# A change to a kernel

A Trainium2 kernel in raw Bass. Each change is traced through the code before it is run; then its result is given, and at the end why.

## The inputs

From the reference program:

~~~python
kernel_name = 'mk_seq_postln_d2_jaxref_r8_d93e1b'
~~~

The reference program's inputs, by name, type and shape:

~~~text
L0_attn_hidden_states: float32 [4, 256, 256]
L0_attn_Wq_a: float32 [256, 192]
L0_attn_q_norm_w: float32 [192]
L0_attn_Wq_b: float32 [192, 3072]
L0_attn_Wk_rope: float32 [256, 64]
L0_attn_Wkv_a: float32 [256, 64]
L0_attn_kv_norm_w: float32 [64]
L0_attn_Wkv_b: float32 [64, 4096]
L0_attn_Wo: float32 [2048, 256]
L0_ffn_gate_w: float32 [16, 256]
L0_ffn_gate_up_proj: float32 [16, 256, 256]
L0_ffn_down_proj: float32 [16, 128, 256]
L1_attn_Wq: float32 [256, 2048]
L1_attn_Wk: float32 [256, 512]
L1_attn_Wv: float32 [256, 512]
L1_attn_Wo: float32 [2048, 256]
L1_attn_bo: float32 [256]
L1_ffn_weight: float32 [256, 256]
L1_ffn_bias: float32 [256]
~~~

## The kernel

This version passes the check below. Parts that the changes do not touch are left out, as marked.

~~~python
from contextlib import ExitStack
import numpy as np
import concourse.bass as bass
from concourse import mybir
F32 = mybir.dt.float32
F32R = mybir.dt.float32r
BF16 = mybir.dt.bfloat16
ALU = mybir.AluOpType
ACT = mybir.ActivationFunctionType
AX_X = mybir.AxisListType.X
P = 128
B, T, D = 4, 256, 256
NT = B * T // P
KD = D // P
H = 16
PAIRS = H // 2
NOPE, ROPE, DV = 128, 64, 128
QL, KVL = 192, 64
QR = QL - P
DQ = 128
G = 4
# ... lines 22 to 30 stand in the diff
        inv = (np.float32(1.0) / np.float32(10000.0) ** (np.arange(0, dim, 2, dtype=np.float32) / np.float32(dim)))
        return (pos[:, None] * inv.astype(np.float32)[None, :]).astype(np.float32)
    a0, a1 = angles(ROPE), angles(DQ)
    c0, s0, c1, s1 = (f(a).astype(np.float32) for a in (a0, a1) for f in (np.cos, np.sin))
    one, zero = np.ones((T, KVL), np.float32), np.zeros((T, KVL), np.float32)
    rope_cos = np.stack([np.concatenate([one, c0, c0], 1).T, np.concatenate([c1, c1], 1).T], 1)
    rope_sin = np.stack([np.concatenate([zero, -s0, s0], 1).T, np.concatenate([-s1, s1], 1).T], 1)
    key_cos = np.concatenate([c0, c0], 1).reshape(T // P, P, ROPE).transpose(1, 0, 2)
    key_sin = np.concatenate([-s0, s0], 1).reshape(T // P, P, ROPE).transpose(1, 0, 2)
    later = np.where(np.arange(P)[None, :] > np.arange(P)[:, None], np.float32(NEG), np.float32(0))
    mask = np.concatenate([later, later], 1)
    maskT = np.concatenate([later.T, later.T], 1)
# ... lines 43 to 60 left out
def raw(ap):
    return ap.bitcast(F32)
# ... lines 63 to 65 left out
def build(nc, a, out, ctx):
    def sb(name, shape, dt=F32, stack=ctx):
        return stack.enter_context(nc.sbuf_tensor(name, shape, dt))
    def sem(name):
        return ctx.enter_context(nc.semaphore(name))
    def sems(prefix, names):
        return dict(**{n: sem(f"{prefix}_{n}") for n in names.split()})
    x_tok = sb("x_tok", [P, NT, D])
    ident = sb("ident", [P, P])
    ident_bf = sb("ident_bf", [P, P], BF16)
    maskT = sb("maskT", [P, 2 * P])
    mask_bf = sb("mask_bf", [P, 2 * P], BF16)
    rope_cos = sb("rope_cos", [P, 2, T])
    rope_sin = sb("rope_sin", [P, 2, T])
    bo_rows = sb("bo_rows", [P, D])
    bias_rows = sb("bias_rows", [P, D])
# ... lines 82 to 85 left out
    square_sum = sb("square_sum", [P, 2, NT])
    var_eps = sb("var_eps", [P, 2, NT])
# ... lines 88 to 93 stand in the diff
    xT_lo = sb("xT_lo", [P, KD, B * T], F32R)
    w_hi = sb("w_hi", [P, 2, 512], F32R)
    w_lo = sb("w_lo", [P, 2, 512], F32R)
    q_sum = sb("q_sum", [P, 2, 2 * T])
    qT = sb("qT", [P, 2, B * T])
    swapped = sb("swapped", [P, 2, 2 * T])
    row_max = sb("row_max", [P, 2, 4])
    neg_max = sb("neg_max", [P, 2, 4])
    row_sum = sb("row_sum", [P, 2, 4])
    inv_sum = sb("inv_sum", [P, 2, 4])
    bank = ctx.enter_context(nc.psum_tensor("bank", [P, 8, 512], F32))
# ... lines 105 to 119 left out
    wq_full = sb("wq_full", [P, KD, H * P])
    wo_full = sb("wo_full", [P, H, D])
    keysT = sb("keysT", [P, G, B * T])
    probs = sb("probs", [P, 2, 2, 3 * P])
    probsT = sb("probsT", [P, 2, 2, 3 * P])
    with ExitStack() as early:
        latT_hi = sb("latT_hi", [P, 2, B * T], F32R, early)
# ... lines 127 to 136 stand in the diff
        wa_raw = sb("wa_raw", [P, KD, PROJ], F32, setup)
    with ExitStack() as layer0:
        ctxT0 = sb("ctxT0", [P, PAIRS, B * T], F32, layer0)
    with ExitStack() as moe:
# ... lines 141 to 156 left out
        wdn_lo = sb("wdn_lo", [P, 2, D], F32R, moe)
        zeros_bf = sb("zeros_bf", [P, 512], BF16, moe)
# ... lines 159 to 170 stand in the diff
        return wo_full if at["layer"] == 0 else wo1_raw
    def ctx_parts(layer, t):
# ... lines 173 to 177 left out
    ffn_w = probs[:].rearrange("p a h n -> p (a h n)")[:, 0:2 * D].rearrange("p (a n) -> p a n", a=2)
    ffn_bw = probsT[:].rearrange("p a h n -> p (a h n)")[:, 0:2 * D].rearrange("p (a n) -> p a n", a=2)
# ... lines 180 to 192 stand in the diff
              "zeros gu_hi gu_lo dn_hi dn_lo up_done silu_done weighted act act_hi act_lo down_done")
# ... lines 194 to 203 stand in the diff
        return bank[:, 2 * par:2 * par + 2, 0:3 * P]
    probsT_bank = bank[:, 4:6, 0:3 * P]
# ... lines 206 to 212 left out
    ctx_banks = bank[:, 4:6, 0:2 * (DV + 1)].rearrange("p h (t n) -> p h t n", t=2)
    def query_bank(p, b):
# ... lines 215 to 224 stand in the diff
        return x[:, k, :].rearrange("p (h e j) -> p h e j", e=2, j=DQ // 2)
    def steps(eng, body):
# ... lines 227 to 243 left out
    def three_pass(eng, dst, s_hi, s_lo, m_hi, m_lo, start, stop):
        eng.matmul(dst, s_hi, m_hi, start=start, stop=False, skip_group_check=True)
# ... lines 246 to 257 stand in the diff
                                   x_tok[:, 2 * b + j, k * P:k * P + P], ident[:])
        mm.then_inc(ln["xT_done"], 1)
    def pe_project_out(eng, at):
        turn, parts = (0, PAIRS) if at["layer"] == 0 else (2, H)
# ... lines 262 to 298 left out
        some = slice(T * b, T * b + T)
# ... lines 300 to 313 left out
    def pe_attention0(eng, at):
        def body(p, b, n, lag, own, more):
# ... lines 316 to 331 left out
            if lag(1):
# ... lines 333 to 341 left out
                mm.then_inc(at["probsT_done"], 1)
            if lag(2):
                b2 = (b - 2) % B
# ... lines 345 to 351 stand in the diff
                    eng.matmul(dst, values[0], pt[:, 0:T], start=True, stop=False, skip_group_check=True)
                    mm = eng.matmul(dst[:, P:T], values[1], pt[:, T:T + P],
                                    start=False, stop=True, skip_group_check=True)
                mm.then_inc(at["ctx_done"], 1)
        steps(eng, body)
    def pe_attention1(eng, at):
        def body(p, b, n, lag, own, more):
# ... lines 359 to 388 left out
            if lag(1):
# ... lines 390 to 394 left out
                for h in range(2):
# ... lines 396 to 398 left out
                    eng.matmul(dst[1], e[:, h * T + P:h * T + T], values[0], start=True, stop=False,
                               skip_group_check=True)
                    mm = eng.matmul(dst[1], e[:, 2 * T + h * P:2 * T + h * P + P], values[1], start=False,
                                    stop=True, skip_group_check=True)
                mm.then_inc(at["ctx_done"], 1)
        steps(eng, body)
    def pe_first_queries(eng, at):
        for b in range(B - 1):
            pe_queries(eng, at, 0, b)
# ... lines 408 to 471 stand in the diff
        pe.wait_ge(ld["gate_in"], 32)
        for k in range(KD):
# ... lines 474 to 486 left out
        def up(e, par, first, j, between=None):
# ... lines 488 to 503 left out
        def down(e, par, last=False):
# ... lines 505 to 596 left out
        for t in range(NT):
# ... lines 598 to 602 left out
            pe.wait_ge(ln["xT_hi_done"], 3 * B + t // 2 + 1)
            pe.wait_ge(ln["xT_lo_done"], 3 * B + t // 2 + 1)
            pe.wait_ge(ln["y_read"], 2 * NT + 4 + t + 1 if t < 4 else 3 * NT + t - 3)
            for k in range(KD):
                mm = three_pass(pe, bank[:, t % 4, 0:D],
                                xT_hi[:, k, t * P:t * P + P], xT_lo[:, k, t * P:t * P + P],
                                w_hi[:, k, 0:D], w_lo[:, k, 0:D], k == 0, k == KD - 1)
            mm.then_inc(ln["y_done"], 1)
    def act_split_x(act, turn, b):
        act.wait_ge(ln["xT_done"], B * turn + b + 1)
        act.activation(xT_hi[:, :, T * b:T * b + T],
                       bank[:, xT_bank(turn, b), :].rearrange("p (k t) -> p k t", k=KD),
                       ACT.Copy).then_inc(ln["xT_hi_done"], 1)
    def tiles_before(b):
        return ((0, 1, 2, 3), (4, 5), (6, 7), ())[b]
    def act_split_ctx(act, at, tiles):
        turn = 2 * at["layer"]
# ... lines 620 to 638 left out
    def act_layer_norm(act, turn, at=None):
# ... lines 640 to 667 left out
    def act_split_w(act, at, p):
        if not (isinstance(p, int) and p == 0):
            act.wait_ge(at["q_done"], 4 * p)
        act.activation(w_hi[:, :, 0:2 * P], wq_full[:, :, bass.ds(2 * P * p, 2 * P)],
                       ACT.Copy).then_inc(at["w_hi_done"], 1)
    def act_swap(act, at, p, b):
# ... lines 674 to 676 left out
        else:
            act.wait_ge(at["q_done"], m + 1)
        if not (isinstance(p, int) and m < 2):
            act.wait_ge(at["q_ready"] if at["layer"] == 0 else at["q_summed"], m - 1)
        r0, rn = (64, 32) if at["layer"] == 0 else (0, 64)
        act.activation(swapped[r0:r0 + rn, b % 2, :], bank[r0 + rn:r0 + 2 * rn, query_bank(p, b), :], ACT.Copy)
# ... lines 683 to 689 stand in the diff
                if not more and b >= 1:
                    act_split_wo(act, at, b - 1)
                if b == 0 and more and lag(1):
                    act_split_w(act, at, p + 1)
                act.wait_ge(at["max_ready"], n + 1)
                if lag(2):
                    act.wait_ge(at["probsT_done"], n - 1)
                for h in range(2):
# ... lines 698 to 704 stand in the diff
                    act_split_w(act, at, p + 1)
                if ahead(p, b, more):
                    act_swap(act, at, *ahead(p, b, more))
            if lag(1):
                act.wait_ge(at["probsT_done"], n)
# ... lines 710 to 756 left out
    def act_first_queries(act, at):
        for b in range(B - 1):
            act_swap(act, at, 0, b)
            if at["layer"] == 1 and b >= 1:
# ... lines 761 to 797 stand in the diff
        act.wait_ge(mo["gate_zero"], 2)
        act.activation(gate_hi[:, :, 0:E], bank[:, 4, 0:KD * E].rearrange("p (k e) -> p k e", k=KD),
                       ACT.Copy).then_inc(mo["gate_hi"], 1)
# ... lines 801 to 888 left out
    def dve_split_x(dve, turn, b):
        dve.wait_ge(ln["xT_hi_done"], B * turn + b + 1)
        sl = (slice(None), slice(None), slice(T * b, T * b + T))
        dve.tensor_tensor(xT_lo[sl], bank[:, xT_bank(turn, b), :].rearrange("p (k t) -> p k t", k=KD),
                          raw(xT_hi[sl]), ALU.subtract).then_inc(ln["xT_lo_done"], 1)
# ... lines 894 to 917 left out
        some = slice(n * quarter, n * quarter + n)
# ... lines 919 to 923 left out
    def dve_layer_norm(dve, turn, y_of, at=None):
# ... lines 925 to 937 left out
        for b in range(B):
# ... lines 939 to 942 left out
            if turn == 2 and b == 3:
                dve.wait_ge(ff["bw_hi"], 1)
                dve.tensor_tensor(w_lo[:, :, 0:D], bank[:, 7, :].rearrange("p (k o) -> p k o", k=KD),
# ... lines 946 to 951 stand in the diff
            dve.wait_ge(ln["y_read"], done)
            for t in (2 * b, 2 * b + 1):
                dve.bn_stats(bn_out[:, t, :], x_tok[:, t, :]).then_inc(ln["stats"], 1)
# ... lines 955 to 972 left out
    def split_w_low(eng, at, p):
        eng.wait_ge(at["w_hi_done"], p + 1)
        eng.tensor_tensor(w_lo[:, :, 0:2 * P], wq_full[:, :, bass.ds(2 * P * p, 2 * P)],
                          raw(w_hi[:, :, 0:2 * P]), ALU.subtract).then_inc(at["w_lo_done"], 1)
# ... lines 977 to 988 left out
        dst = qT[:, :, T * b:T * b + T] if at["layer"] == 0 else pair_view(q_sum[:, b % 2, :])
        dve.tensor_tensor(dst, pair_view(bank[:, query_bank(p, b), :]), cos_rows(at["layer"]),
                          ALU.mult).then_inc(at["cos_done"], 1)
# ... lines 992 to 1001 left out
    def dve_keys(dve, at, p, b):
        m = 4 * p + b
        keys = keysT[:, bass.ds(p // 2, 1), T * b:T * b + T].rearrange("p g n -> p (g n)")
        if not (isinstance(p, int) and m < 2):
            dve.wait_ge(at["scores_done"], m - 1)
        dve.tensor_copy(k_hi[:, b % 2, :], keys).then_inc(at["k_hi_done"], 1)
# ... lines 1008 to 1014 stand in the diff
            dve.wait_ge(at["inv_ready"], m + 1)
# ... lines 1016 to 1020 left out
            ins.then_inc(at["probs_ready"], 1)
        def body(p, b, n, lag, own, more):
            par = b % 2
            if own:
                dve.wait_ge(at["scores_done"], n + 1)
                sc = scores_of(par)
# ... lines 1027 to 1033 stand in the diff
            if own:
                normalise(n, par)
# ... lines 1036 to 1079 left out
    def _(dve):
        dve.wait_ge(su["wa_hi"], 1)
# ... lines 1082 to 1091 stand in the diff
            return x[:, :, c0:c1].unsqueeze(1).broadcast_to([P, B, 2, c1 - c0])
        half = ROPE // 2
        dve.tensor_tensor(kt, kr, table(key_cos, 0, ROPE), ALU.mult).then_inc(su["key_steps"], 1)
        dve.tensor_tensor(kp[:, :, :, 0:half], kr[:, :, :, half:ROPE], table(key_sin, 0, half),
                          ALU.mult).then_inc(su["key_steps"], 1)
        dve.tensor_tensor(kp[:, :, :, half:ROPE], kr[:, :, :, 0:half], table(key_sin, half, ROPE),
# ... lines 1098 to 1133 stand in the diff
        dve.tensor_tensor(gate_lo[:, :, 0:E], bank[:, 4, 0:KD * E].rearrange("p (k e) -> p k e", k=KD),
                          raw(gate_hi[:, :, 0:E]), ALU.subtract).then_inc(mo["gate_lo"], 1)
# ... lines 1136 to 1213 left out
            dve.tensor_tensor(dst, pair_view(bank[:, i % 4, :]), cos_rows(1), ALU.mult).then_inc(kv["cos_done"], 1)
# ... lines 1215 to 1224 left out
        r0 = 64 if at["layer"] == 0 else 0
        pool.wait_ge(at["swap_done"], m + 1)
        sw = pair_view(swapped[r0:P, b % 2, :])
        pool.tensor_tensor(sw, sw, sin_rows(at["layer"], r0), ALU.mult).then_inc(at["sin_done"], 1)
# ... lines 1229 to 1232 left out
            pool.tensor_tensor(q, q, sw, ALU.add).then_inc(at["q_ready"], 1)
    def pool_attention(pool, at):
# ... lines 1235 to 1240 left out
                pool.tensor_tensor(pr[:, 2 * T:3 * T], pr[:, 2 * T:3 * T], maskT[:], ALU.add).then_inc(at["masked"], 1)
# ... lines 1242 to 1250 left out
        pool.wait_ge(at["q_ready"], 4 * PAIRS)
        split_wo_low(pool, at, 2)
    @block.gpsimd
    def _(pool):
        pool.dma_start(ident_bf[:], a["c_ident"]).then_inc(ld["bf_in"], 16)
# ... lines 1256 to 1269 stand in the diff
        pool.wait_ge(mo["gate_zero"], 2)
        pool.wait_ge(mo["zeros"], 1)
# ... lines 1272 to 1302 left out
        for i in range(2 * G):
            pool.wait_ge(kv["swap_done"], i + 1)
            sw = pair_view(swapped[:, i % 2, :])
            pool.tensor_tensor(sw, sw, sin_rows(1, 0), ALU.mult).then_inc(kv["sin_done"], 1)
        pool_attention(pool, at1)
        def add_rows(turn, rows):
            for b in range(B):
                pool.wait_ge(ln["x_new"], NT * turn + 2 * b + 2)
                pool.wait_ge(ln["xT_done"], B * (turn + 1) + b + 1)
                xb = x_tok[:, 2 * b:2 * b + 2, :]
                pool.tensor_tensor(xb, xb, rows[:].unsqueeze(1).broadcast_to([P, 2, D]),
                                   ALU.add).then_inc(ln["rows_added"], 1)
        pool.wait_ge(ld["consts_in"], 16 * N_CONSTS)
        add_rows(1, bo_rows)
# ... lines 1317 to 1341 stand in the diff
        gate_up = a["gate_up"].rearrange("e (k p) f -> p e k f", p=P)
        down_w = a["down"].rearrange("e p n -> p e n")
        def load_expert(e, par):
            sp.dma_start(wgu_raw[:, par, :].rearrange("p (k f) -> p k f", k=KD),
                         gate_up[:, e, :, :]).then_inc(expert_in[par], 16)
# ... lines 1347 to 1371 left out
        sp.dma_start(wo1_raw[:], a["Wo1"].rearrange("(h p) n -> p h n", p=P)).then_inc(ld["wo1_in"], 16)
        sp.wait_ge(at1["ctx_done"], 4 * PAIRS)
        sp.dma_start(ffn_w, a["ffn_w"].rearrange("(o p) n -> p o n", p=P)).then_inc(ld["ffn_in"], 16)
        for b in range(B):
            sp.wait_ge(ln["x_new"], 3 * NT + 2 * b + 2)
# ... lines 1377 to 1392 stand in the diff
    out = nc.dram_tensor("out_0", (B, T, D), F32, kind="ExternalOutput").ap()
    program(nc, aps, out)
    return run_bass_kernel_spmd(nc, [arrays], core_ids=[0]).results[0]["out_0"]
~~~

## The check

Each version is built for the chip and then run in the instruction-level simulator with its race detector on. The run must end, and the outputs must be finite and agree with the reference within bounds. A version can fail by a data race, a semaphore race, a deadlock, NaN or inf, wrong values, a read of memory that it has not written, or a refusal by the build. The simulator fills memory that was never written with NaN and refuses most reads of bytes that still belong to an earlier tile.

## Change 1, to the kernel above

~~~diff
--- before.py
+++ after.py
@@ -22,9 +22,11 @@
 E, FF = 16, 128
 LN_EPS, RMS_EPS = 1e-5, 1e-6
 NEG = -1e30
-ROUTE_STEPS, FFN_STEPS, N_CONSTS = 21, 6, 9
-HEAD = 2 * P + 2 * KVL
+ROUTE_STEPS, FFN_STEPS, N_CONSTS = 21, 6, 10
 PROJ = QL + KVL + ROPE
+QD = 2 * P
+QK_COLS = QD + KVL
+VO_COLS = KVL + D
 def shape_constants():
     pos = np.arange(T, dtype=np.float32)
     def angles(dim):
@@ -88,6 +90,8 @@
     deviation = sb("deviation", [P, 2, NT])
     inv_dev = sb("inv_dev", [P, 2, NT])
     shift = sb("shift", [P, NT])
+    q_scale = sb("q_scale", [P, B, 2])
+    q_minus = sb("q_minus", [P, B, 2])
     with ExitStack() as before_last_layer:
         wo1_raw = sb("wo1_raw", [P, H, D], F32, before_last_layer)
     xT_hi = sb("xT_hi", [P, KD, B * T], F32R)
@@ -127,10 +131,13 @@
         latT_lo = sb("latT_lo", [P, 2, B * T], F32R, early)
     v_tok = sb("v_tok", [P, NT, G, DV + 1])
     with ExitStack() as setup:
-        wqb_raw = sb("wqb_raw", [P, 2, H * (NOPE + ROPE)], F32, setup)
-        wkvb_raw = sb("wkvb_raw", [KVL, H * (NOPE + DV)], F32, setup)
-        wo_raw = sb("wo_raw", [P, H, D], F32, setup)
-        qn_rows = sb("qn_rows", [P, QL], F32, setup)
+        wqk_raw = sb("wqk_raw", [P, H, QK_COLS], F32, setup)
+        rope_raw = sb("rope_raw", [P, 2, H * ROPE], F32, setup)
+        wvo_raw = sb("wvo_raw", [P, H, VO_COLS], F32, setup)
+        fold_T = sb("fold_T", [P, 2, QD], F32, setup)
+        qn_rows = sb("qn_rows", [P, QD], F32, setup)
+        qn_cols = sb("qn_cols", [P, 2], F32, setup)
+        ones_col = sb("ones_col", [P, 1], F32, setup)
         kvn_rows = sb("kvn_rows", [P, KVL], F32, setup)
         key_cos = sb("key_cos", [P, 2, ROPE], F32, setup)
         key_sin = sb("key_sin", [P, 2, ROPE], F32, setup)
@@ -159,12 +166,11 @@
         wk_raw = sb("wk_raw", [P, KD, G * DQ], F32, moe)
         wv_raw = sb("wv_raw", [P, KD, G * DV], F32, moe)
     ctxT1 = sb("ctxT1", [P, H, B * T])
-    qlat_tok = qT[:].rearrange("p h t -> p (h t)")[:, 0:NT * QL].rearrange("p (t f) -> p t f", f=QL)
     key_tok = keysT[:, 1, :].rearrange("p (t f) -> p t f", f=P)
     key_part = swapped[:].rearrange("p a b -> p (a b)")[:, 0:NT * ROPE].rearrange("p (t f) -> p t f", f=ROPE)
-    headT = probs[:].rearrange("p a h n -> p (a h n)")[:, 0:4 * HEAD].rearrange("p (a n) -> p a n", a=4)
-    squares = probsT[:].rearrange("p a h n -> p (a h n)")[:, 0:NT * QL].rearrange("p (t n) -> p t n", n=QL)
     key_sq = q_sum[:].rearrange("p a n -> p (a n)")[:, 0:NT * KVL].rearrange("p (t n) -> p t n", n=KVL)
+    lat_sq = [x[:].rearrange("p a h n -> p (a h n)")[:, 0:B * T] for x in (probs, probsT)]
+    xT_raw = x_tok[:].rearrange("p t d -> p (t d)").rearrange("p (k n) -> p k n", k=KD)
     wv_hi = comb_rows[:, 0, :].bitcast(F32R).rearrange("p (k n) -> p k n", k=KD)
     wv_lo = comb_rows[:, 1, :].bitcast(F32R).rearrange("p (k n) -> p k n", k=KD)
     def wo_raw_of(at):
@@ -180,13 +186,15 @@
     comb_dram = nc.dram_tensor("comb_dram", (E, B * T), F32, kind="Internal").ap()
     x_dram = a["x"].rearrange("b (j p) d -> p (b j) d", p=P)
     out_dram = out.rearrange("b (j p) d -> p (b j) d", p=P)
-    x_in = [sem(f"x_in{b}") for b in range(B)]
+    xT_in = [sem(f"xT_in{j}") for j in range(2)]
+    wqk_in = [sem(f"wqk_in{j}") for j in range(2)]
     expert_in = [sem("expert_in0"), sem("expert_in1")]
     comb_in = [sem("comb_in0"), sem("comb_in1")]
-    ld = sems("load", "ident_in consts_in bf_in alibi_in wa_in wqb_in wkvb_in wo0_in gate_in wkv1_in wq1_in wo1_in ffn_in "
+    ld = sems("load", "ident_in consts_in bf_in alibi_in wa_in rope_in wvo_in x_in gate_in wkv1_in wq1_in wo1_in ffn_in "
               "comb_out stored")
-    su = sems("setup", "wa_hi wa_lo proj_done sq_done rms_var rms_sqrt rms_inv latents key_steps latT_done latT_hi_done "
-              "latT_lo_done keysT_copied headT_done headT_copied fold_done fold_q_copied fold_o_copied rope_cols")
+    su = sems("setup", "wa_hi wa_lo keys_done lat_done sq_done kv_squared kv_summed rms_var kv_sqrt kv_inv key_steps latents "
+              "latT_hi_done latT_lo_done sums_done q_var q_sqrt q_inv q_scaled ones keyT_done keysT_copied fold_done "
+              "fold_scaled fold_T_done fold_q_copied fold_o_done fold_o_copied rope_cols")
     ln = sems("norm", "xT_done xT_hi_done xT_lo_done y_done rows_added y_read stats var_ready moments_ready sqrt_done "
               "inv_ready shift_ready x_new")
     mo = sems("moe", "gateT_done gate_zero gate_hi gate_lo logits_done sigmoid_done p_done step combT_done combT_copied comb_ready "
@@ -194,10 +202,10 @@
     kv = sems("kv1", "wk_hi wk_lo k_done cos_done swap_done sin_done k_ready wv_hi wv_lo v_done v_copied ones wq_perm")
     ff = sems("ffn", "abs_done step bwT_done bw_hi bw_lo")
     def attention(name, layer):
-        names = ("w_hi_done w_lo_done q_done cos_done swap_done sin_done q_ready scores_done max_step max_ready "
-                 "q_summed q_hi_done k_hi_done k_copied capped masked exp_done inv_ready probs_ready probsT_done "
-                 "probsT_copied ctx_done ctx_norm ctxT_done "
-                 "ctx_copied wo_hi_done wo_lo_done wo_lo_rest ctx_hi_done ctx_lo_done").split()
+        names = ("w_hi_done w_lo_done q_done cos_done swap_done sin_done q_ready scores_done exp_done inv_ready ctx_done "
+                 "ctx_copied wo_hi_done wo_lo_done wo_lo_rest ctx_hi_done ctx_lo_done ").split()
+        names += ("max_step max_ready probs_ready probsT_done probsT_copied" if layer == 0 else
+                  "q_summed q_hi_done k_hi_done k_copied capped masked ctx_norm ctxT_done").split()
         return dict(layer=layer, **{n: sem(f"{name}_{n}") for n in names})
     at0, at1 = attention("a0", 0), attention("a1", 1)
     def scores_of(par):
@@ -215,10 +223,15 @@
         return 4 + b if isinstance(p, int) and p == 0 and b < 2 else QRY
     def comb_bank(e, j):
         return 2 * e + j
-    def lat_bank(b):
-        return (2 * b + 4) % NT
+    def lat_bank(j, k):
+        return 2 + 2 * j + k
+    SUMS = 7
+    def fold_bank(g):
+        return 6 + g % 2
+    def fold_o_bank(g):
+        return 2 + g // 2
     def xT_bank(turn, b):
-        return b if turn == 0 else 4 + b
+        return 4 + b
     def perm_in(x, k, heads):
         return x[:, k, :].rearrange("p (h j e) -> p h e j", h=heads, e=2)
     def perm_out(x, k):
@@ -246,12 +259,7 @@
         eng.matmul(dst, s_hi, m_lo, start=False, stop=False, skip_group_check=True)
         return eng.matmul(dst, s_lo, m_hi, start=False, stop=stop, skip_group_check=True)
     def pe_transpose_x(eng, turn, b):
-        if turn == 0:
-            eng.wait_ge(x_in[b], 16)
-            if b == 0:
-                eng.wait_ge(ld["ident_in"], 16)
-        else:
-            eng.wait_ge(ln["x_new"], NT * (turn - 1) + 2 * b + 2)
+        eng.wait_ge(ln["x_new"], NT * (turn - 1) + 2 * b + 2)
         for k in range(KD):
             for j in range(2):
                 mm = eng.transpose(bank[:, xT_bank(turn, b), k * T + j * P:k * T + j * P + P],
@@ -345,7 +353,7 @@
                 eng.wait_ge(at["probsT_copied"], n - 1)
                 if lag(3):
                     eng.wait_ge(at["ctx_copied"], n - 2)
-                values = [key_tok[:, (2 * b2 + j + 4) % NT, 0:KVL] for j in range(2)]
+                values = [key_tok[:, 2 * b2 + j, 0:KVL] for j in range(2)]
                 for h in range(2):
                     pt = probsT[:, b % 2, h, :]
                     dst = bank[64 * h:64 * h + 64, CTX, 0:T]
@@ -408,64 +416,86 @@
     block = ctx.enter_context(nc.Block())
     @block.tensor
     def _(pe):
-        for b in range(B):
-            pe_transpose_x(pe, 0, b)
+        def project_keys(j):
+            pe.wait_ge(ln["xT_hi_done"], 2 * j + 2)
+            pe.wait_ge(ln["xT_lo_done"], 2 * j + 2)
+            for t in range(4 * j, 4 * j + 4):
+                for k in range(KD):
+                    mm = three_pass(pe, bank[:, j, (t % 4) * P:(t % 4) * P + P],
+                                    xT_hi[:, k, t * P:t * P + P], xT_lo[:, k, t * P:t * P + P],
+                                    w_hi[:, k, QL:PROJ], w_lo[:, k, QL:PROJ], k == 0, k == KD - 1)
+            mm.then_inc(su["keys_done"], 1)
+        def project_queries(j):
+            half = slice(512 * j, 512 * j + 512)
+            for c, (c0, c1) in enumerate(((0, P), (P, QL))):
+                for k in range(KD):
+                    mm = three_pass(pe, bank[0:c1 - c0, lat_bank(j, c), :], w_hi[:, k, c0:c1], w_lo[:, k, c0:c1],
+                                    xT_hi[:, k, half], xT_lo[:, k, half], k == 0, k == KD - 1)
+                mm.then_inc(su["lat_done"], 1)
+        def fold_queries(g):
+            if g >= 2:
+                pe.wait_ge(su["fold_q_copied"], g - 1)
+            for h in range(2):
+                raw_h = wqk_raw[:, 2 * g + h, :]
+                mm = pe.matmul(bank[64 * h:64 * h + 64, fold_bank(g), 0:QD], raw_h[:, QD:QK_COLS], raw_h[:, 0:QD],
+                               start=True, stop=True)
+            mm.then_inc(su["fold_done"], 1)
+        def turn_fold(g):
+            pe.wait_ge(su["fold_scaled"], g + 1)
+            for k in range(2):
+                mm = pe.transpose(bank[:, fold_bank(g), QD + k * P:QD + k * P + P], fold_T[:, g % 2, k * P:k * P + P],
+                                  ident[:])
+            mm.then_inc(su["fold_T_done"], 1)
+        def turn_keys(j):
+            pe.wait_ge(su["latents"], 4 * j + 4)
+            for t in range(4 * j, 4 * j + 4):
+                mm = pe.transpose(bank[:, j, (t % 4) * P:(t % 4) * P + P], key_tok[:, t, :], ident[:])
+            mm.then_inc(su["keyT_done"], 1)
+        def sum_squares():
+            pe.wait_ge(su["ones"], 1)
+            pe.wait_ge(su["sq_done"], 4)
+            for b in range(B):
+                for j in range(2):
+                    t, col = 2 * b + j, 2 * b + 1 - j
+                    dst = bank[:, SUMS, col:col + 1]
+                    pe.matmul(dst, lat_sq[0][:, t * P:t * P + P], ones_col[:], start=True, stop=False,
+                              skip_group_check=True)
+                    mm = pe.matmul(dst, lat_sq[1][0:QR, t * P:t * P + P], ones_col[0:QR, :], start=False, stop=True,
+                                   skip_group_check=True)
+            mm.then_inc(su["sums_done"], 1)
         pe.wait_ge(su["wa_hi"], 1)
         pe.wait_ge(su["wa_lo"], 1)
-        for t in range(NT):
-            need = max(t // 2 + 1, t - 3)
-            pe.wait_ge(ln["xT_hi_done"], need)
-            pe.wait_ge(ln["xT_lo_done"], need)
-            for k in range(KD):
-                mm = three_pass(pe, bank[:, (t + 4) % NT, 0:PROJ],
-                                xT_hi[:, k, t * P:t * P + P], xT_lo[:, k, t * P:t * P + P],
-                                w_hi[:, k, 0:PROJ], w_lo[:, k, 0:PROJ], k == 0, k == KD - 1)
-            mm.then_inc(su["proj_done"], 1)
+        for j in range(2):
+            project_keys(j)
+        for j in range(2):
+            project_queries(j)
+        pe.wait_ge(wqk_in[0], 16)
+        fold_queries(0)
+        sum_squares()
+        pe.wait_ge(su["q_var"], 1)
+        fold_queries(1)
+        pe.wait_ge(ld["ident_in"], 16)
         pe.wait_ge(su["key_steps"], 4)
-        for b in range(B):
-            pe.wait_ge(su["latents"], 4 * b + 4)
-            for k, rows in ((0, P), (1, QR)):
-                for j in range(2):
-                    pe.transpose(bank[0:rows, lat_bank(b), k * T + j * P:k * T + j * P + P],
-                                 qlat_tok[:, 2 * b + j, k * P:k * P + rows], ident[:])
-            for j in range(2):
-                mm = pe.transpose(bank[:, lat_bank(b) + 1, j * P:j * P + P], key_tok[:, (2 * b + j + 4) % NT, :], ident[:])
-            mm.then_inc(su["latT_done"], 1)
-        pe.wait_ge(su["latT_hi_done"], B)
-        pe.wait_ge(su["latT_lo_done"], B)
-        pe.wait_ge(su["keysT_copied"], B)
-        pe.wait_ge(ld["wqb_in"], 48)
-        pe.wait_ge(ld["wkvb_in"], 16)
-        for h in range(H + 3):
-            if h < H:
-                if h >= 4:
-                    pe.wait_ge(su["headT_copied"], h - 3)
-                dst = bank[:, 4 + h % 4, :]
-                for k in range(2):
-                    c = h * (NOPE + ROPE)
-                    pe.transpose(dst[:, k * P:k * P + P], wqb_raw[:, k, c:c + NOPE], ident[:])
-                c = h * (NOPE + DV)
-                pe.transpose(dst[:, 2 * P:2 * P + KVL], wkvb_raw[:, c:c + NOPE], ident[0:KVL, 0:KVL])
-                pe.transpose(dst[:, 2 * P + KVL:HEAD], wkvb_raw[:, c + NOPE:c + NOPE + DV],
-                             ident[0:KVL, 0:KVL]).then_inc(su["headT_done"], 1)
-            if h >= 3:
-                g = h - 3
-                pe.wait_ge(su["headT_copied"], g + 1)
-                if g == 0:
-                    pe.wait_ge(ld["wo0_in"], 16)
-                if g >= 2:
-                    pe.wait_ge(su["fold_q_copied"], g - 1)
-                if g >= 4 and g % 2 == 0:
-                    pe.wait_ge(su["fold_o_copied"], g // 2 - 1)
-                ht = headT[:, g % 4, :]
-                for k in range(2):
-                    pe.matmul(bank[:, g % 2, k * KVL:k * KVL + KVL], ht[:, k * P:k * P + P],
-                              ht[:, 2 * P:2 * P + KVL], start=True, stop=True)
-                r = 64 * (g % 2)
-                pe.matmul(bank[r:r + 64, 2 + (g // 2) % 2, 0:D], ht[:, 2 * P + KVL:HEAD], wo_raw[:, g, :],
-                          start=True, stop=True).then_inc(su["fold_done"], 1)
-        pe.wait_ge(su["fold_q_copied"], H)
-        pe.wait_ge(su["fold_o_copied"], PAIRS)
+        for j in range(2):
+            turn_keys(j)
+        for g in range(PAIRS):
+            turn_fold(g)
+            if g + 2 < PAIRS:
+                if g + 2 == 4:
+                    pe.wait_ge(wqk_in[1], 16)
+                fold_queries(g + 2)
+        pe.wait_ge(ld["wvo_in"], 16)
+        pe.wait_ge(su["latT_lo_done"], 4)
+        for g in range(PAIRS):
+            for h in range(2):
+                raw_h = wvo_raw[:, 2 * g + h, :]
+                mm = pe.matmul(bank[64 * h:64 * h + 64, fold_o_bank(g), (g % 2) * D:(g % 2) * D + D],
+                               raw_h[:, 0:KVL], raw_h[:, KVL:VO_COLS], start=True, stop=True, skip_group_check=True)
+            if g % 2:
+                mm.then_inc(su["fold_o_done"], 1)
+        pe.wait_ge(su["fold_q_copied"], PAIRS)
+        pe.wait_ge(su["fold_o_copied"], 4)
+        pe.wait_ge(su["latT_hi_done"], 4)
         pe.wait_ge(ld["bf_in"], 32)
         pe_first_queries(pe, at0)
         pe_attention0(pe, at0)
@@ -683,7 +713,6 @@
         act.activation(swapped[r0 + rn:r0 + 2 * rn, b % 2, :], bank[r0:r0 + rn, query_bank(p, b), :],
                        ACT.Copy).then_inc(at["swap_done"], 1)
     def act_attention0(act, at):
-        scale = (NOPE + ROPE) ** -0.5
         def body(p, b, n, lag, own, more):
             par = b % 2
             if own:
@@ -698,7 +727,7 @@
                     for tile, c0, c1 in ((0, 0, T), (1, T, T + P)):
                         i = 2 * tile + h
                         ins = act.activation(probs[:, par, h, c0:c1], bank[:, 2 * par + h, c0:c1], ACT.Exp,
-                                             bias=neg_max[:, par, i:i + 1], scale=scale,
+                                             bias=neg_max[:, par, i:i + 1], scale=q_scale[:, b, tile:tile + 1],
                                              accum_out=row_sum[:, par, i:i + 1])
                 ins.then_inc(at["exp_done"], 1)
                 if b == 0 and more and not lag(1):
@@ -761,37 +790,46 @@
                 act_query_hi(act, at, 0, b - 1)
     @block.scalar
     def _(act):
-        act.wait_ge(ld["wa_in"], 48)
+        act.wait_ge(ld["wa_in"], 16)
         act.activation(w_hi[:, :, 0:PROJ], wa_raw[:], ACT.Copy).then_inc(su["wa_hi"], 1)
         for b in range(B):
-            act_split_x(act, 0, b)
-        for t in range(NT):
-            act.wait_ge(su["proj_done"], t + 1)
-            src = bank[:, (t + 4) % NT, :]
-            act.activation(squares[:, t, :], src[:, 0:QL], ACT.Square,
-                           accum_out=square_sum[:, 0, t:t + 1]).then_inc(su["sq_done"], 1)
-            act.activation(key_sq[:, t, :], src[:, QL:QL + KVL], ACT.Square,
-                           accum_out=square_sum[:, 1, t:t + 1]).then_inc(su["sq_done"], 1)
-        act.wait_ge(su["rms_var"], 2)
-        act.activation(deviation[:], var_eps[:], ACT.Sqrt).then_inc(su["rms_sqrt"], 1)
-        for b in range(B):
-            act.wait_ge(su["latT_done"], b + 1)
-            act.activation(latT_hi[:, 0, T * b:T * b + T], bank[:, lat_bank(b), 0:T], ACT.Copy)
-            act.activation(latT_hi[0:QR, 1, T * b:T * b + T], bank[0:QR, lat_bank(b), T:2 * T],
-                           ACT.Copy).then_inc(su["latT_hi_done"], 1)
-            act.activation(keysT[:, 0, T * b:T * b + T], bank[:, lat_bank(b) + 1, 0:T],
-                           ACT.Copy).then_inc(su["keysT_copied"], 1)
-        for h in range(H):
-            if h == 8:
-                act.wait_ge(su["rope_cols"], 2)
-                act.wait_ge(su["fold_q_copied"], 2)
-                act_split_w(act, at0, 0)
-            act.wait_ge(su["headT_done"], h + 1)
-            if h >= 4:
-                act.wait_ge(su["fold_done"], h - 3)
-            act.activation(headT[:, h % 4, :], bank[:, 4 + h % 4, 0:HEAD],
-                           ACT.Copy).then_inc(su["headT_copied"], 1)
-        act.wait_ge(su["fold_q_copied"], H)
+            if b % 2 == 0:
+                act.wait_ge(xT_in[b // 2], 16)
+            act.activation(xT_hi[:, :, T * b:T * b + T], xT_raw[:, :, T * b:T * b + T],
+                           ACT.Copy).then_inc(ln["xT_hi_done"], 1)
+        for j in range(2):
+            half = slice(512 * j, 512 * j + 512)
+            act.wait_ge(su["keys_done"], j + 1)
+            act.activation(key_sq[:, 4 * j:4 * j + 4, :],
+                           bank[:, j, :].rearrange("p (t f) -> p t f", f=P)[:, :, 0:KVL],
+                           ACT.Square).then_inc(su["kv_squared"], 1)
+            for c, rows in enumerate((P, QR)):
+                act.wait_ge(su["lat_done"], 2 * j + c + 1)
+                src = bank[0:rows, lat_bank(j, c), :]
+                act.activation(latT_hi[0:rows, c, half], src, ACT.Copy).then_inc(su["latT_hi_done"], 1)
+                act.activation(lat_sq[c][0:rows, half], src, ACT.Square).then_inc(su["sq_done"], 1)
+        act.wait_ge(su["rms_var"], 1)
+        act.activation(deviation[:, 1, :], var_eps[:, 1, :], ACT.Sqrt).then_inc(su["kv_sqrt"], 1)
+        for j in range(2):
+            act.wait_ge(su["keyT_done"], j + 1)
+            act.activation(keysT[:, 0, 512 * j:512 * j + 512], bank[:, j, :], ACT.Copy).then_inc(su["keysT_copied"], 1)
+        for g in range(PAIRS):
+            if g == 2:
+                act.wait_ge(su["q_var"], 1)
+                act.activation(deviation[:, 0, :], var_eps[:, 0, :], ACT.Sqrt).then_inc(su["q_sqrt"], 1)
+            act.wait_ge(su["fold_T_done"], g + 1)
+            act.activation(wq_full[:, :, 2 * g * P:2 * g * P + 2 * P]
+                           .rearrange("p k (h f) -> p k h f", h=2)[:, :, :, 0:KVL],
+                           bank[:, fold_bank(g), QD:2 * QD].rearrange("p (k h f) -> p k h f", k=2, h=2),
+                           ACT.Copy).then_inc(su["fold_q_copied"], 1)
+        act.wait_ge(su["rope_cols"], 2)
+        act.wait_ge(su["fold_q_copied"], 1)
+        act_split_w(act, at0, 0)
+        for i in range(4):
+            act.wait_ge(su["fold_o_done"], i + 1)
+            act.activation(wo_full[:, 2 * i:2 * i + 2, :], bank[:, fold_o_bank(2 * i), :].rearrange("p (g n) -> p g n", g=2),
+                           ACT.Copy).then_inc(su["fold_o_copied"], 1)
+        act.wait_ge(su["q_scaled"], 2)
         act_first_queries(act, at0)
         act_attention0(act, at0)
         act.wait_ge(mo["gateT_done"], 1)
@@ -946,6 +984,8 @@
                                   raw(w_hi[:, :, 0:D]), ALU.subtract).then_inc(ff["bw_lo"], 1)
             if turn >= 2:
                 dve.wait_ge(ln["rows_added"], B * (turn - 2) + b + 1)
+            if turn == 0 and b == 0:
+                dve.wait_ge(ld["x_in"], 16)
             two, done = slice(2 * b, 2 * b + 2), NT * turn + 2 * b + 2
             dve.wait_ge(ln["y_done"], done)
             dve.tensor_tensor(x_tok[:, two, :], y_of(b), x_tok[:, two, :], ALU.add).then_inc(ln["y_read"], 2)
@@ -1008,7 +1048,6 @@
         dve.wait_ge(at["k_hi_done"], m + 1)
         dve.tensor_tensor(k_lo[:, b % 2, :], keys, raw(k_hi[:, b % 2, :]), ALU.subtract).then_inc(at["k_copied"], 1)
     def dve_attention0(dve, at):
-        scale = (NOPE + ROPE) ** -0.5
         def normalise(m, par):
             dve.wait_ge(at["exp_done"], m + 1)
             dve.reciprocal(inv_sum[:, par, :], row_sum[:, par, :]).then_inc(at["inv_ready"], 1)
@@ -1027,7 +1066,9 @@
                 dve.tensor_reduce(row_max[:, par, 0:2], sc[:, :, 0:T], AX_X, ALU.max).then_inc(at["max_step"], 1)
                 dve.tensor_reduce(row_max[:, par, 2:4], sc[:, :, T:T + P], AX_X, ALU.max).then_inc(at["max_step"], 1)
                 dve.wait_ge(at["max_step"], 2 * n + 2)
-                dve.tensor_scalar(neg_max[:, par, :], row_max[:, par, :], -scale, None,
+                dve.tensor_tensor(neg_max[:, par, :].rearrange("p (t h) -> p t h", t=2),
+                                  row_max[:, par, :].rearrange("p (t h) -> p t h", t=2),
+                                  q_minus[:, b, :].unsqueeze(2).broadcast_to([P, 2, 2]),
                                   ALU.mult).then_inc(at["max_ready"], 1)
             if own and ahead(p, b, more):
                 dve_cos(dve, at, *ahead(p, b, more))
@@ -1082,10 +1123,17 @@
         dve.tensor_tensor(w_lo[:, :, 0:PROJ], wa_raw[:], raw(w_hi[:, :, 0:PROJ]),
                           ALU.subtract).then_inc(su["wa_lo"], 1)
         for b in range(B):
-            dve_split_x(dve, 0, b)
+            dve.wait_ge(ln["xT_hi_done"], b + 1)
+            sl = (slice(None), slice(None), slice(T * b, T * b + T))
+            dve.tensor_tensor(xT_lo[sl], xT_raw[sl], raw(xT_hi[sl]), ALU.subtract).then_inc(ln["xT_lo_done"], 1)
         dve.wait_ge(ld["consts_in"], 16 * N_CONSTS)
-        dve.wait_ge(su["sq_done"], 2 * NT)
-        kr = bank[:, :, QL + KVL:PROJ].rearrange("p (b j) f -> p b j f", j=2)
+        dve.wait_ge(su["kv_squared"], 2)
+        dve.tensor_reduce(square_sum[:, 1, :], key_sq, AX_X, ALU.add).then_inc(su["kv_summed"], 1)
+        dve.wait_ge(su["kv_summed"], 1)
+        dve.tensor_scalar(var_eps[:, 1, :], square_sum[:, 1, :], 1.0 / KVL, RMS_EPS, ALU.mult,
+                          ALU.add).then_inc(su["rms_var"], 1)
+        kv_rows = bank[:, 0:2, :].rearrange("p j (t f) -> p (j t) f", f=P)
+        kr = kv_rows[:, :, KVL:P].rearrange("p (b j) f -> p b j f", j=2)
         kp = key_part.rearrange("p (b j) f -> p b j f", j=2)
         kt = key_tok[:, :, KVL:P].rearrange("p (b j) f -> p b j f", j=2)
         def table(x, c0, c1):
@@ -1098,36 +1146,40 @@
                           ALU.mult).then_inc(su["key_steps"], 1)
         dve.wait_ge(su["key_steps"], 3)
         dve.tensor_tensor(kt, kt, kp, ALU.add).then_inc(su["key_steps"], 1)
-        dve.tensor_scalar(var_eps[:, 0, :], square_sum[:, 0, :], 1.0 / QL, RMS_EPS, ALU.mult,
-                          ALU.add).then_inc(su["rms_var"], 1)
-        dve.tensor_scalar(var_eps[:, 1, :], square_sum[:, 1, :], 1.0 / KVL, RMS_EPS, ALU.mult,
-                          ALU.add).then_inc(su["rms_var"], 1)
-        dve.wait_ge(su["rms_sqrt"], 1)
-        dve.reciprocal(inv_dev[:], deviation[:]).then_inc(su["rms_inv"], 1)
-        dve.wait_ge(su["rms_inv"], 1)
+        dve.wait_ge(su["kv_sqrt"], 1)
+        dve.reciprocal(inv_dev[:, 1, :], deviation[:, 1, :]).then_inc(su["kv_inv"], 1)
+        dve.wait_ge(su["kv_inv"], 1)
         for t in range(NT):
-            src = bank[:, (t + 4) % NT, :]
-            dve.scalar_tensor_tensor(out=qlat_tok[:, t, :], in0=src[:, 0:QL], scalar=inv_dev[:, 0, t:t + 1],
-                                     in1=qn_rows[:], op0=ALU.mult, op1=ALU.mult).then_inc(su["latents"], 1)
-            dve.scalar_tensor_tensor(out=key_tok[:, (t + 4) % NT, 0:KVL], in0=src[:, QL:QL + KVL],
+            dve.scalar_tensor_tensor(out=key_tok[:, t, 0:KVL], in0=kv_rows[:, t, 0:KVL],
                                      scalar=inv_dev[:, 1, t:t + 1], in1=kvn_rows[:], op0=ALU.mult,
                                      op1=ALU.mult).then_inc(su["latents"], 1)
-        for b in range(B):
-            dve.wait_ge(su["latT_hi_done"], b + 1)
-            some = slice(T * b, T * b + T)
-            dve.tensor_tensor(latT_lo[:, 0, some], bank[:, lat_bank(b), 0:T], raw(latT_hi[:, 0, some]), ALU.subtract)
-            dve.tensor_tensor(latT_hi[QR:P, 1, some], bank[0:QR, lat_bank(b), T:2 * T],
-                              raw(latT_hi[0:QR, 1, some]), ALU.subtract).then_inc(su["latT_lo_done"], 1)
-        for h in range(H):
-            if h == 6:
-                split_w_low(dve, at0, 0)
-            dve.wait_ge(su["fold_done"], h + 1)
-            dve.tensor_copy(wq_full[:, :, h * P:h * P + KVL],
-                            bank[:, h % 2, 0:2 * KVL].rearrange("p (k f) -> p k f", k=2))\
-               .then_inc(su["fold_q_copied"], 1)
-            if h % 2:
-                dve.tensor_copy(wo_full[:, h // 2, :], bank[:, 2 + (h // 2) % 2, 0:D])\
-                   .then_inc(su["fold_o_copied"], 1)
+        dve.wait_ge(su["sums_done"], 1)
+        dve.tensor_scalar(var_eps[:, 0, :], bank[:, SUMS, 0:NT], 1.0 / QL, RMS_EPS, ALU.mult,
+                          ALU.add).then_inc(su["q_var"], 1)
+        for j in range(2):
+            some = slice(512 * j, 512 * j + 512)
+            dve.wait_ge(su["sq_done"], 2 * j + 1)
+            dve.tensor_tensor(latT_lo[:, 0, some], bank[:, lat_bank(j, 0), :], raw(latT_hi[:, 0, some]),
+                              ALU.subtract).then_inc(su["latT_lo_done"], 1)
+            dve.wait_ge(su["sq_done"], 2 * j + 2)
+            dve.tensor_tensor(latT_hi[QR:P, 1, some], bank[0:QR, lat_bank(j, 1), :], raw(latT_hi[0:QR, 1, some]),
+                              ALU.subtract).then_inc(su["latT_lo_done"], 1)
+        for g in range(PAIRS):
+            if g == 2:
+                dve.wait_ge(su["q_sqrt"], 1)
+                dve.reciprocal(inv_dev[:, 0, :], deviation[:, 0, :]).then_inc(su["q_inv"], 1)
+                dve.wait_ge(su["q_inv"], 1)
+                scale = (NOPE + ROPE) ** -0.5
+                inv = inv_dev[:, 0, :].rearrange("p (b t) -> p b t", t=2)
+                dve.tensor_scalar(q_scale[:], inv, scale, None, ALU.mult).then_inc(su["q_scaled"], 1)
+                dve.tensor_scalar(q_minus[:], inv, -scale, None, ALU.mult).then_inc(su["q_scaled"], 1)
+            dve.wait_ge(su["fold_done"], g + 1)
+            if g >= 2:
+                dve.wait_ge(su["fold_T_done"], g - 1)
+            dve.tensor_tensor(fold_T[:, g % 2, :], bank[:, fold_bank(g), 0:QD], qn_rows[:],
+                              ALU.mult).then_inc(su["fold_scaled"], 1)
+        split_w_low(dve, at0, 0)
+        dve.wait_ge(su["q_scaled"], 2)
         dve_first_queries(dve, at0)
         dve_attention0(dve, at0)
         dve.wait_ge(mo["gate_hi"], 1)
@@ -1256,14 +1308,16 @@
         pool.dma_start(mask_bf[:], a["c_mask"]).then_inc(ld["bf_in"], 16)
         pool.dma_start(alibi_queries[:], a["c_alibi_queries"]).then_inc(ld["alibi_in"], 16)
         pool.dma_start(alibi_keys[:], a["c_alibi_keys"]).then_inc(ld["alibi_in"], 16)
-        pool.wait_ge(ld["wqb_in"], 48)
+        pool.memset(ones_col[:], 1.0).then_inc(su["ones"], 1)
+        pool.wait_ge(ld["rope_in"], 32)
         for k in range(2):
-            src = wqb_raw[:, k, :].rearrange("p (h f) -> p h f", h=H)[:, :, NOPE:NOPE + ROPE]
+            src = rope_raw[:, k, :].rearrange("p (h f) -> p h f", h=H)
             dst = wq_full[:, k, :].rearrange("p (h f) -> p h f", h=H)[:, :, KVL:P]
-            pool.tensor_copy(dst, src).then_inc(su["rope_cols"], 1)
+            pool.tensor_scalar(dst, src, qn_cols[:, k:k + 1], None, ALU.mult).then_inc(su["rope_cols"], 1)
         pool.wait_ge(ld["consts_in"], 16 * N_CONSTS)
         pool.wait_ge(su["rope_cols"], 2)
-        pool.wait_ge(su["fold_done"], H)
+        pool.wait_ge(su["fold_o_done"], 4)
+        pool.wait_ge(su["fold_T_done"], PAIRS)
         pool.memset(raw(gate_hi[:]), 0.0).then_inc(mo["gate_zero"], 1)
         pool.memset(raw(gate_lo[:]), 0.0).then_inc(mo["gate_zero"], 1)
         pool.memset(zeros_bf[:], 0.0).then_inc(mo["zeros"], 1)
@@ -1317,25 +1371,31 @@
         add_rows(2, bias_rows)
     @block.sync
     def _(sp):
+        sp.dma_start(wa_raw[:], a["wa"]).then_inc(ld["wa_in"], 16)
+        for j in range(2):
+            half = slice(512 * j, 512 * j + 512)
+            sp.dma_start(xT_raw[:, :, half], a["xT"][:, :, half]).then_inc(xT_in[j], 16)
         sp.dma_start(ident[:], a["c_ident"]).then_inc(ld["ident_in"], 16)
-        for b in range(B):
-            sp.dma_start(x_tok[:, 2 * b:2 * b + 2, :], x_dram[:, 2 * b:2 * b + 2, :]).then_inc(x_in[b], 16)
-            if b == 0:
-                for name, c0, c1 in (("Wq_a", 0, QL), ("Wkv_a", QL, QL + KVL), ("Wk_rope", QL + KVL, PROJ)):
-                    sp.dma_start(wa_raw[:, :, c0:c1],
-                                 a[name].rearrange("(k p) n -> p k n", p=P)).then_inc(ld["wa_in"], 16)
-        consts = [(maskT[:], a["c_maskT"]), (rope_cos[:], a["c_rope_cos"]), (rope_sin[:], a["c_rope_sin"]),
-                  (key_cos[:], a["c_key_cos"]), (key_sin[:], a["c_key_sin"])]
-        for dst, name in ((qn_rows, "q_norm_w"), (kvn_rows, "kv_norm_w"), (bo_rows, "bo"), (bias_rows, "ffn_bias")):
-            consts.append((dst[:], a[name].partition_broadcast(P)))
+        consts = [(key_cos[:], a["c_key_cos"]), (key_sin[:], a["c_key_sin"]),
+                  (kvn_rows[:], a["kv_norm_w"].partition_broadcast(P)),
+                  (qn_rows[:, 0:QL], a["q_norm_w"].partition_broadcast(P)),
+                  (qn_rows[:, QL:QD], a["q_norm_w"][P:QL].partition_broadcast(P)),
+                  (maskT[:], a["c_maskT"]), (rope_cos[:], a["c_rope_cos"]), (rope_sin[:], a["c_rope_sin"]),
+                  (bo_rows[:], a["bo"].partition_broadcast(P)), (bias_rows[:], a["ffn_bias"].partition_broadcast(P))]
         assert len(consts) == N_CONSTS
-        for dst, src in consts:
+        for dst, src in consts[0:5]:
             sp.dma_start(dst, src).then_inc(ld["consts_in"], 16)
-        for rows, k, r0 in ((slice(0, P), 0, 0), (slice(0, QR), 1, P), (slice(QR, P), 1, P)):
-            sp.dma_start(wqb_raw[rows, k, :], a["Wq_b"][r0:r0 + rows.stop - rows.start, :]).then_inc(ld["wqb_in"], 16)
-        sp.dma_start(wkvb_raw[:], a["Wkv_b"]).then_inc(ld["wkvb_in"], 16)
-        sp.dma_start(wo_raw[:], a["Wo0"].rearrange("(h p) n -> p h n", p=P)).then_inc(ld["wo0_in"], 16)
-        sp.wait_ge(su["fold_done"], H)
+        sp.dma_start(wqk_raw[:, 0:PAIRS, :], a["wqk"][:, 0:PAIRS, :]).then_inc(wqk_in[0], 16)
+        sp.dma_start(wqk_raw[:, PAIRS:H, :], a["wqk"][:, PAIRS:H, :]).then_inc(wqk_in[1], 16)
+        sp.dma_start(qn_cols[:], a["qn_cols"]).then_inc(ld["rope_in"], 16)
+        sp.dma_start(rope_raw[:], a["wq_rope"]).then_inc(ld["rope_in"], 16)
+        sp.dma_start(wvo_raw[:], a["wvo"]).then_inc(ld["wvo_in"], 16)
+        for dst, src in consts[5:10]:
+            sp.dma_start(dst, src).then_inc(ld["consts_in"], 16)
+        sp.wait_ge(ln["xT_lo_done"], B)
+        sp.dma_start(x_tok[:], x_dram).then_inc(ld["x_in"], 16)
+        sp.wait_ge(su["fold_o_done"], 4)
+        sp.wait_ge(su["fold_T_done"], PAIRS)
         sp.wait_ge(su["rope_cols"], 2)
         sp.dma_start(gate_raw[:], a["gate_w"]).then_inc(ld["gate_in"], 16)
         sp.dma_start(rank[:], a["c_rank"]).then_inc(ld["gate_in"], 16)
@@ -1377,16 +1437,33 @@
             sp.dma_start(out_dram[:, 2 * b:2 * b + 2, :], x_tok[:, 2 * b:2 * b + 2, :]).then_inc(ld["stored"], 16)
         sp.wait_ge(ld["stored"], 16 * B)
 _NAMES = dict(
-    x="L0_attn_hidden_states", Wq_a="L0_attn_Wq_a", q_norm_w="L0_attn_q_norm_w", Wq_b="L0_attn_Wq_b",
-    Wk_rope="L0_attn_Wk_rope", Wkv_a="L0_attn_Wkv_a", kv_norm_w="L0_attn_kv_norm_w", Wkv_b="L0_attn_Wkv_b",
-    Wo0="L0_attn_Wo", gate_w="L0_ffn_gate_w", gate_up="L0_ffn_gate_up_proj", down="L0_ffn_down_proj",
+    x="L0_attn_hidden_states", q_norm_w="L0_attn_q_norm_w", kv_norm_w="L0_attn_kv_norm_w",
+    gate_w="L0_ffn_gate_w", gate_up="L0_ffn_gate_up_proj", down="L0_ffn_down_proj",
     Wq1="L1_attn_Wq", Wk1="L1_attn_Wk", Wv1="L1_attn_Wv", Wo1="L1_attn_Wo", bo="L1_attn_bo",
     ffn_w="L1_ffn_weight", ffn_bias="L1_ffn_bias")
+def laid_out(inputs):
+    def arr(name):
+        return np.asarray(inputs[name])
+    x = arr("L0_attn_hidden_states").reshape(B * T, KD, P)
+    wa = np.concatenate([arr("L0_attn_" + n) for n in ("Wq_a", "Wkv_a", "Wk_rope")], 1)
+    wq_b = arr("L0_attn_Wq_b").reshape(QL, H, NOPE + ROPE)
+    wkv_b = arr("L0_attn_Wkv_b").reshape(KVL, H, NOPE + DV)
+    again = np.concatenate([np.arange(QL), np.arange(P, QL)])
+    q_part = wq_b[again, :, 0:NOPE].transpose(2, 1, 0)
+    k_part = wkv_b[:, :, 0:NOPE].transpose(2, 1, 0)
+    v_part = wkv_b[:, :, NOPE:].transpose(2, 1, 0)
+    wo = arr("L0_attn_Wo").reshape(H, DV, D).transpose(1, 0, 2)
+    rope = wq_b[again, :, NOPE:].reshape(2, P, H * ROPE).transpose(1, 0, 2)
+    out = dict(xT=x.transpose(2, 1, 0), wa=wa.reshape(KD, P, PROJ).transpose(1, 0, 2),
+               wqk=np.concatenate([q_part, k_part], 2), wvo=np.concatenate([v_part, wo], 2), wq_rope=rope,
+               qn_cols=arr("L0_attn_q_norm_w")[again].reshape(2, P).T)
+    return {k: np.ascontiguousarray(v) for k, v in out.items()}
 def kernel(**inputs):
     import concourse.bacc as bacc
     from concourse.bass_utils import run_bass_kernel_spmd
     nc = bacc.Bacc("TRN2", target_bir_lowering=False, num_devices=1)
     arrays = {f"in_{k}": np.ascontiguousarray(inputs[name]) for k, name in _NAMES.items()}
+    arrays.update({f"in_{k}": v for k, v in laid_out(inputs).items()})
     arrays.update({f"in_{k}": v for k, v in shape_constants().items()})
     aps = {k[3:]: nc.dram_tensor(k, v.shape, mybir.dt.from_np(v.dtype), kind="ExternalInput").ap()
            for k, v in arrays.items()}
~~~

### Trace

1. Inventory in diff order.
   - Constants: `N_CONSTS` becomes 10; `QD`=256, `QK_COLS`=320, `VO_COLS`=320.
   - New tiles: `q_scale`, `q_minus`, `wqk_raw`, `rope_raw`, `wvo_raw`, `fold_T`, `qn_cols`, `ones_col`. The old setup raws go.
   - Views: `lat_sq` over `probs`/`probsT`, `xT_raw` over `x_tok`; `headT`, `squares` and `qlat_tok` go.
   - Semaphores: `xT_in`, `wqk_in`, the `ld`, `su` and attention name lists. `ln` keeps its names.
   - Banks: `lat_bank` 2..5, `SUMS` 7, `fold_bank` 6/7, `fold_o_bank` 2..5, `xT_bank` always 4+b.
   - `pe_transpose_x`: the turn 0 arm goes. `values` now uses tile `2*b2+j`.
   - PE setup: transposes and the old fold are replaced by keys, queries, sums and the new fold.
   - ACT, DVE: turn 0 splits, norms and fold copies rewritten; the softmax scale becomes per row.
   - `dve_layer_norm`: turn 0 waits for `x_in`.
   - Pool: `ones_col`, rope scaling, new waits. SP: new load order. Host: `laid_out`.

2. Constants and loads. `consts` holds 5 + 5 = 10 entries, and `N_CONSTS` is 10. `rope_in` receives 2 increments of 16, and Pool waits for 32. `wa_in` receives 16, and ACT waits for 16. `qn_rows[:, 0:192]` and `[:, 192:256]` together cover the 256 columns that `fold_T` reads. These counts agree.

3. Is `x_tok` overwritten while its alias is still read? ACT reads `xT_raw` into `xT_hi` and increments `xT_hi_done`. DVE waits `ln["xT_hi_done"], b + 1`, reads `xT_raw`, and increments `xT_lo_done`. SP's `sp.wait_ge(ln["xT_lo_done"], B)` follows both sets of readers, and the first layer norm waits `x_in` 16. Closed by that SP wait.

4. Banks 0 and 1. `project_keys(j)` fills bank j. ACT squares it, and DVE reads it for the rope and for `latents`. `turn_keys(0)` waits `key_steps` 4 and `latents` 4. DVE then has t = 4..7 left, all in bank 1, while PE writes bank 0; `turn_keys(1)` waits for 8. DVE's earlier wait for `kv_squared` 2 puts ACT's reads before these increments. No overlap remains.

5. Bank 7 serves both `SUMS` and `fold_bank(1)`. `sum_squares` writes columns 0..7, with each t at `2*b+1-j`. PE then waits `q_var` 1, which DVE raises on reading those columns, before `fold_queries(1)`. Could that wait form a cycle? DVE needs `kv_squared` 2, `kv_sqrt` and `sums_done`. ACT gives the first two from `keys_done`, `lat_done` and `rms_var`, and PE issued all of its part earlier. No cycle.
   The column order `2*b+1-j` swaps tiles within a batch relative to `2*b+j`. Whether the query tiles are visited in that order rests on left-out lines of attention 0, so nothing is concluded from it.

6. The fold. For g = 0, PE writes bank 6 columns 0..255, and DVE scales them into `fold_T` slot 0 (`fold_scaled` 1). `turn_fold(0)` writes columns 256..511 of bank 6 after that wait, and ACT copies them out (`fold_q_copied` 1). `fold_queries(2)` waits `fold_q_copied` 1. DVE's slot 0 rewrite at g = 2 waits `fold_T_done` 1. At g = 7 the same distances hold.
   Banks 2..5 are rewritten after `latT_lo_done` 4, and DVE's waits on `sq_done` put ACT's reads of those banks first. PE does not enter the queries before `fold_q_copied` 8 and `fold_o_copied` 4. Ordered.

7. Operand legality. `ones_col` is an fp32 SBUF tile written by a Pool memset, and PE waits `ones` 1. Pool's `tensor_scalar` uses SBUF operands only. The latent subtractions take one PSUM and one SBUF input, within the Trainium skill's PSUM limit of one PSUM tensor input for a VectorE instruction. Nothing here stops the build.

8. The removed turn 0 block also carried increments, so each `ln` counter needs a recount. The old PE block ran `pe_transpose_x(pe, 0, b)` for b = 0..3, each ending in `mm.then_inc(ln["xT_done"], 1)`: four increments. The new turn 0 code on ACT increments `ln["xT_hi_done"]` four times, and DVE increments `ln["xT_lo_done"]` four times, so those two totals are unchanged. Does any new line replace the four on `xT_done`? The new PE block increments `keys_done`, `lat_done`, `fold_done`, `fold_T_done`, `keyT_done`, `sums_done` and `fold_o_done`. The ACT, DVE, Pool and SP hunks do not name `xT_done` either. So turn 0 now contributes zero.

9. Were the waits rebased? `act_split_x` is outside the hunks and still reads `act.wait_ge(ln["xT_done"], B * turn + b + 1)`. For turn 1, b = 0 this asks for 5. `pe_transpose_x(turn=1)` waits `x_new` 2, 4, 6, 8 and gives values 1, 2, 3, 4. The value 5 can come only from turn 2, whose first transpose waits `x_new` 8 + 2 = 10. That needs the second layer norm, hence the expert layer's output, hence the split of turn 1's x. Each side waits for the other.

10. A second place shows the same deficit without any left-out line of ACT. Pool's `add_rows(2, bias_rows)` waits `B * (turn + 1) + b + 1` = 13 for b = 0, and 16 for b = 3. Transposes remain for turns 1, 2 and 3; the final PE loop reads turn 3's x, and the output store follows the last norm. Their total is 12, so 13 is never reached. DVE at turn 3 waits `ln["rows_added"], B * (turn - 2) + b + 1` = 5, which only that `add_rows` can supply. SP's `x_new` wait for the store stays unmet, so the run cannot end.
    Could a left-out line add increments? It would be an unchanged line that also ran before, when the thresholds and the sixteen transposes matched exactly.

11. Remaining places, briefly. `q_minus` broadcast gives [P,2,2] with tile outer and head inner, which matches `i = 2 * tile + h`. `q_scale` is ready by `q_scaled` 2 on both ACT and DVE. The host's `again` index repeats rows 128..191, which pairs with the low half of `latT_hi` in partitions 64..127.

12. Weighing. The setup stage appears ordered by its waits. The lost four `xT_done` increments are certain on every schedule and bite at the first split after layer 0's norm, before any output exists. The forecast is a hang with ACT waiting for 5 against a final value of 4.

Verdict before the run: it deadlocks (chance of passing: 4 in 100).

### Result

The version deadlocked.

~~~text
DeadlockException: Deadlock detected!
simulate(): machine quiescent with 21 timeline(s) still parked — deadlock:
  core 0 I-2789: parked on SemWait { wait: SyncWait { sync_type: semaphore, id: 152, ant_name: Some("norm_xT_done"), wait_mode: sem_ge_imm, wait_value: Some(5), wait_reg: None }, receive_overhead_ns: 8 }
  core 0 I-3647: parked on SemWait { wait: SyncWait { sync_type: semaphore, id: 153, ant_name: Some("norm_xT_hi_done"), wait_mode: sem_ge_imm, wait_value: Some(5), wait_reg: None }, receive_overhead_ns: 7 }
  core 0 I-4524: parked on SemWait { wait: SyncWait { sync_type: semaphore, id: 118, ant_name: Some("load_wq1_in"), wait_mode: sem_ge_imm, wait_value: Some(16), wait_reg: None }, receive_overhead_ns: 8 }
  core 0 I-4759: parked on SemWait { wait: SyncWait { sync_type: semaphore, id: 155, ant_name: Some("norm_y_done"), wait_mode: sem_ge_imm, wait_value: Some(8), wait_reg: None }, receive_overhead_ns: 0 }
[cut]
~~~

## Trying a fix

Steps 8 and 9 found this fault. The first parked line, `norm_xT_done` with `wait_value: Some(5)`, is `act_split_x` at turn 1, b = 0. The `norm_xT_hi_done` 5 line follows from it. Both printed `xT_done` waits, this one and step 10's in `add_rows`, need rebasing by `B`.

~~~diff
--- before.py
+++ after.py
@@ -640,5 +640,5 @@
             mm.then_inc(ln["y_done"], 1)
     def act_split_x(act, turn, b):
-        act.wait_ge(ln["xT_done"], B * turn + b + 1)
+        act.wait_ge(ln["xT_done"], B * (turn - 1) + b + 1)
         act.activation(xT_hi[:, :, T * b:T * b + T],
                        bank[:, xT_bank(turn, b), :].rearrange("p (k t) -> p k t", k=KD),
@@ -1363,5 +1363,5 @@
             for b in range(B):
                 pool.wait_ge(ln["x_new"], NT * turn + 2 * b + 2)
-                pool.wait_ge(ln["xT_done"], B * (turn + 1) + b + 1)
+                pool.wait_ge(ln["xT_done"], B * turn + b + 1)
                 xb = x_tok[:, 2 * b:2 * b + 2, :]
                 pool.tensor_tensor(xb, xb, rows[:].unsqueeze(1).broadcast_to([P, 2, D]),
~~~

Turn 1 now waits for 1 to 4, turn 2 for 5 to 8 and turn 3 for 9 to 12, which are the counts the remaining transposes give. `add_rows` asks for 5 to 8 and then 9 to 12, so it still follows the transposes that read its rows. The `xT_hi_done` and `xT_lo_done` thresholds stay, since turn 0 still raises them. A left-out wait on `xT_done`, or a fault hidden in the later stages, is the main risk. Chance of passing: 88 in 100.

The patched version passed the check.

The run confirms that the two rebased waits together let the program end with good values; neither hunk ran alone, and the patched version was not run on a chip. No fault appeared behind the deadlock. The patch cures the fault: each wait again stands for its own turn's transposes. It adds no order, gives up no part of the change, and the printed lines show no other place to mend.

## Why change 1 failed

The rule comes from the code: a `wait_ge` threshold must be reachable from the increments still issued, and those increments must not depend on the wait itself. In the kernel before the change, turn 0's four transposes supplied the offset that both unchanged waits assumed. A chip would hang as well, since nothing else raises this semaphore (not run).

The trace in hindsight. Steps 8 and 9 decided it: four increments lost, and 5 demanded at turn 1, b = 0.

Step 12 is false in "against a final value of 4". The message shows a wait for `norm_y_done` 8 still parked, so batch 3 of the first norm never finished and `x_new` stayed below 8. Turn 1's fourth transpose waits for 8, so the count was at most 3. For the same reason "at the first split after layer 0's norm" is false: the stall falls inside that norm.

Step 10's second deficit, 13 against 12, is real, but Pool would park sooner. `add_rows(1, bo_rows)` already asks for 9, and turns 1 and 2 give 8. Turn 3's transposes need the turn 2 norm, which waits for `rows_added` 1 from that same call. That stall was not run by itself, and the patched version removes both deficits.

Step 5 left the column order open because it rested on left-out lines; the patched version keeps that order, so its values hold in the simulator.

To carry over. When a change deletes a stage that incremented a cumulative semaphore, recount the total and recompute every remaining threshold on it, including those in unchanged helpers on other engines.
